# A change to a kernel

A Trainium2 kernel in raw Bass. Each change is traced through the code before it is run; then its result is given, and at the end why.

## The inputs

The reference program's inputs, by name, type and shape:

~~~text
x: float32 [625, 1024]
src: int32 [10000]
dst: int32 [10000]
L0_gnn_W: float32 [1024, 1024]
L0_gnn_b: float32 [1024]
L0_ffn_lin0_w: float32 [1024, 1024]
L0_ffn_lin0_b: float32 [1024]
L0_ffn_swi1_w1: float32 [1024, 1024]
L0_ffn_swi1_b1: float32 [1024]
L0_ffn_swi1_w2: float32 [1024, 1024]
L0_ffn_swi1_b2: float32 [1024]
L0_ffn_gate_w: float32 [8, 1024]
L0_ffn_exp_w1: float32 [8, 1024, 1024]
L0_ffn_exp_w3: float32 [8, 1024, 1024]
L0_ffn_exp_w2: float32 [8, 1024, 1024]
L0_ffn_sh_w1: float32 [1024, 2048]
L0_ffn_sh_w3: float32 [1024, 2048]
L0_ffn_sh_w2: float32 [2048, 1024]
L0_ffn_lin1_w: float32 [1024, 1024]
L0_ffn_lin1_b: float32 [1024]
L0_ffn_swi2_w1: float32 [1024, 1024]
L0_ffn_swi2_b1: float32 [1024]
L0_ffn_swi2_w2: float32 [1024, 1024]
L0_ffn_swi2_b2: float32 [1024]
~~~

## The kernel

This version passes the check below. Parts that the changes do not touch are left out, as marked.

~~~python
import concourse.bass as bass
from concourse import mybir
from contextlib import ExitStack
T = 625
D = 1024
EDGES = 10000
EXPERTS = 8
TOP = 4
P = 128
KC = D // P
TT = 125
# ... lines 12 to 17 stand in the diff
BIAS = 2048
CAP = 344
WIDTHS = (CAP, 332, 328, 324, 316, 312, 304, 296)
SLOT_TILES = [(0, P), (P, P), (2 * P, CAP - 2 * P)]
RING = 4
OV_SLOTS = P
OV_ROUNDS = -(-(T - WIDTHS[-1]) // OV_SLOTS)
OV_ALL = OV_ROUNDS * OV_SLOTS
UNITS_UP = 2 * KC
UNITS_EXPERT = 3 * KC
# ... lines 28 to 31 left out
U_EXP = U_SHA + UNITS_EXPERT
U_SHB = U_EXP + EXPERTS * UNITS_EXPERT
# ... lines 34 to 37 left out
def build(nc, x, src, dst, gnn_b, biases, gate, stream, out):
# ... lines 39 to 46 left out
    AX = mybir.AxisListType
# ... lines 48 to 52 left out
    with ctx:
        def sb(name, shape, dt):
            return ctx.enter_context(nc.sbuf_tensor(name, shape, dt))
        def sem(name):
            return ctx.enter_context(nc.semaphore(name))
        act_a = sb("act_a", [P, 2, NT * D], f32r)
        act_b = sb("act_b", [P, 2, NT * D], f32r)
        act_x = sb("act_x", [P, 2, NT * TP], f32r)
        rows = sb("rows", [P, NT, D], f32)
        gath = sb("gath", [P, 3 * D + 68], f32)
        yrow = sb("yrow", [P, 3, D], f32)
        raw = sb("raw", [P, RING, D], f32)
        w_hi = sb("w_hi", [P, RING, D], f32r)
        w_lo = sb("w_lo", [P, RING, D], f32r)
        silu = sb("silu", [P, TP], f32)
        prod = sb("prod", [P, 2, TP], f32)
        ident = sb("ident", [P, P], f32)
# ... lines 70 to 76 left out
        lg = sb("lg", [P, NT, EXPERTS], f32)
# ... lines 78 to 84 left out
        col1 = sb("col1", [P, NT], f32)
# ... lines 86 to 104 left out
        acc = ctx.enter_context(nc.psum_tensor("acc", [P, 8, 512], f32))
        TPB = 4
        def hl(t, n, w):
            return [t[:, s, 0:n * w].rearrange("p (k w) -> p k w", w=w) for s in range(2)]
        a_hi, a_lo = hl(act_a, KC, TP)
        b_hi, b_lo = hl(act_b, KC, TP)
        e_hi, e_lo = hl(act_x, KC, CAP)
        g_hi, g_lo = hl(act_b, KC, CAP)
        h_hi, h_lo = hl(act_b, NT, D)
# ... lines 114 to 123 stand in the diff
        OHR = 4
        oh_dst = scratch16[:, 0:OHR * 626].rearrange("p (s w) -> p s w", w=626)
        ones16 = scratch16[:, 5416:5416 + 126]
        oh_src = scratch16[:, OHR * 626:OHR * 626 + OHR * HT].rearrange("p (s w) -> p s w", w=HT)
        onehot = yr.bitcast(f16)[:, 0:2 * NT * CAP].rearrange("p (e i c) -> p e i c", e=2, i=NT)
        iota = yr.bitcast(f16)[:, 3776:3776 + TP]
# ... lines 130 to 146 left out
        def halves(t):
            return t.rearrange("p (h n) -> p h n", h=2)
# ... lines 149 to 160 left out
        stage_last = [pw[:, 960 + 128 * n:960 + 128 * n + TP - LAST] for n in range(2)]
        AGG = [(0, 0), (1, 0), (0, 1), (1, 1)] + [(r, q) for r in range(2, NT) for q in range(2)]
        def ysum(m):
            return rows[:, :, :].rearrange("p i d -> p (i d)")[:, m * TP:(m + 1) * TP]
        raw_loaded = [sem(f"raw_loaded{s}") for s in range(RING)]
        hi_split = sem("hi_split")
        lo_split = sem("lo_split")
        unit_done = sem("unit_done")
        const_ready = sem("const_ready")
        ident_zero = sem("ident_zero")
        tri_set = sem("tri_set")
        idx_loaded = sem("idx_loaded")
        x_loaded = [sem(f"x_loaded{i}") for i in range(NT)]
        small_loaded = sem("small_loaded")
        self_ready = sem("self_ready")
        onehot_ready = sem("onehot_ready")
# ... lines 177 to 216 left out
        class Stage:
            def __init__(self, name, base):
                self.base = base
                self.silu = sem(name + "_silu")
                self.prod = sem(name + "_prod")
                self.hi = sem(name + "_hi")
                self.lo = sem(name + "_lo")
# ... lines 224 to 227 left out
        shb = Stage("shb", U_SHB)
# ... lines 229 to 237 left out
        gate_split = sem("gate_split")
        gate_loaded = sem("gate_loaded")
        logits_summed = sem("logits_summed")
        logits_copied = sem("logits_copied")
# ... lines 242 to 258 left out
        yt_copied = sem("yt_copied")
# ... lines 260 to 288 left out
        ov_silu = sem("ov_silu")
# ... lines 290 to 292 left out
        ov_yt = sem("ov_yt")
# ... lines 294 to 302 left out
        def fullest(eng):
            eng.wait_ge(routed, 1)
            return eng.value_load(most_i[0:1, 0:1], min_val=0, max_val=T)
# ... lines 306 to 311 left out
        def _(sp):
# ... lines 313 to 332 left out
            with sp.Fori(0, EXPERTS) as r:
                expert = sp.value_load(order_i[0:1, bass.ds(r, 1)], min_val=0, max_val=EXPERTS - 1)
# ... lines 335 to 348 left out
        def split_hi(u, off):
            s = arrived(nc.scalar, u, off)
            nc.scalar.activation(w_hi[:, s, :], raw[:, s, :], ACT.Copy).then_inc(hi_split, 1)
        def split_lo(u, off):
# ... lines 353 to 357 left out
            for c0 in (0, D // 2):
                c = slice(c0, c0 + D // 2)
                last = nc.gpsimd.tensor_tensor(w_lo[:, s, c], raw[:, s, c], w_hi[:, s, c].bitcast(f32),
# ... lines 361 to 363 left out
        def _(pool):
# ... lines 365 to 371 left out
            pool.memset(ident[:, :], 0.0).then_inc(ident_zero, 1)
# ... lines 373 to 380 left out
            pool.tensor_copy(ident16[:, :], ident[:, :]).then_inc(self_ready, 1)
# ... lines 382 to 405 left out
            pool.affine_select(out=lower[:, :, :], in_=lower[:, :, :], compare_op=ALU.is_gt, fill=0.0,
                               base=0, pattern=[[1, EXPERTS], [-1, EXPERTS]],
# ... lines 408 to 492 left out
        def _(act):
# ... lines 494 to 516 left out
            def xt_high(i):
                for q in range(2):
                    n = 2 * i + q
                    act.wait_ge(xt_done, n + 1)
                    act.activation(a_hi[:, 4 * q:4 * q + 4, i * TT:(i + 1) * TT],
                                   acc[:, XB[n], 0:4 * TT].rearrange("p (k t) -> p k t", k=4),
                                   ACT.Copy).then_inc(xt_hi, 1)
# ... lines 524 to 532 left out
            def h_high(m):
                act.wait_ge(gnn_tp, 2 * m + 1)
                o = slice(m * P, (m + 1) * P)
                act.activation(h_hi[0:TT, 0:4, o], acc[0:TT, 5, :].rearrange("p (i d) -> p i d", d=P),
                               ACT.Copy).then_inc(gnn_hi, 1)
            def h_high_last(m):
                act.wait_ge(gnn_tp, 2 * m + 2)
                act.activation(h_hi[0:TT, 4, m * P:(m + 1) * P], acc[0:TT, H_LAST_BANK[m], 0:P],
                               ACT.Copy).then_inc(gnn_hi, 1)
# ... lines 542 to 544 left out
            for m in range(KC):
# ... lines 546 to 553 left out
                if m == 0:
                    for i in range(NT):
                        act.wait_ge(upper_ready, i + 1)
                        act.activation(counts[0:TT, i, HT:TP], upper_i[i % 2][0:TT, :],
                                       ACT.Copy).then_inc(high_copied, 1)
# ... lines 559 to 581 left out
            def ln_high(i):
                for q in range(2):
                    act.wait_ge(ln_tp, 2 * i + q + 1)
                    act.activation(a_hi[:, 4 * q:4 * q + 4, i * TT:(i + 1) * TT],
                                   acc[:, TPB + (2 * i + q) % 4, 0:500].rearrange("p (k t) -> p k t", k=4),
                                   ACT.Copy).then_inc(ln_hi, 1)
            def save_x1(i):
                act.dma_start(x1_dram[i * TT:(i + 1) * TT, :], rows[0:TT, i, :]).then_inc(x1_saved, 16)
            act.dma_start(gate_raw, gate).then_inc(gate_loaded, 16)
# ... lines 591 to 606 left out
            def linear_hi(st, o_hi, b, pairs):
                for m in range(KC):
                    split_hi(st.base, m + 3)
                    act.wait_ge(unit_done, st.base + m + 1)
                    act.activation(halves(o_hi[:, m, :]), acc_dense(pairs[m]), ACT.Identity,
                                   bias=bias[:, b, m:m + 1]).then_inc(st.hi, 1)
            def gated_pair(st, m, o_hi, b, last=False):
                if st.base + 2 * m + 3 < UNITS:
                    split_hi(st.base, 2 * m + 3)
                act.wait_ge(unit_done, st.base + 2 * m + 1)
                if m >= 1:
                    act.wait_ge(st.prod, m)
                kw = {} if b is None else {"bias": bias[:, b, m:m + 1]}
                act.activation(halves(silu[:, :]), acc_dense(0), ACT.Silu, **kw).then_inc(st.silu, 1)
                if st.base + 2 * m + 4 < UNITS:
                    split_hi(st.base, 2 * m + 4)
                if o_hi is not None:
                    act.wait_ge(st.prod, m + 1)
# ... lines 625 to 631 stand in the diff
            act.dma_start(h_rows_dram.rearrange("(i p) d -> p i d", p=TT), rows[0:TT, :, :]).then_inc(h_saved, 16)
            for m in range(KC):
                gated_pair(sha, m, b_hi, None)
                if m == 1:
                    act.wait_ge(shifted, 1)
                    act.activation(score[0:TT, :, :], lg[0:TT, :, :], ACT.Exp).then_inc(exped, 1)
            def expert_in_hi(e, m):
                act.wait_ge(xe_tp, e * KC + (m + 1))
                act.activation(e_hi[:, m, :], acc[:, TPB + 2 + m % 2, 0:CAP], ACT.Copy).then_inc(xe_hi, 1)
            for m in range(KC):
                split_hi(U_SHA + UNITS_UP, m + 3)
                act.wait_ge(unit_done, U_SHA + UNITS_UP + m + 1)
                if m == 0:
                    act.wait_ge(h_saved, 16)
                act.activation(halves(ysum(m)), acc_dense(m % 2), ACT.Copy).then_inc(sha_y, 1)
                expert_in_hi(0, m)
            def expert(e, nxt):
                base = e * UNITS_EXPERT + U_EXP
                for m in range(KC):
                    split_hi(base, 2 * m + 3)
                    act.wait_ge(unit_done, base + (2 * m + 1))
                    if m >= 1:
                        act.wait_ge(exp.prod, e * KC + m)
                    act.activation(silu[:, 0:CAP], acc[:, 2 * m % 4, 0:CAP], ACT.Silu).then_inc(exp.silu, 1)
                    split_hi(base, 2 * m + 4)
                    act.wait_ge(exp.prod, e * KC + (m + 1))
                    act.activation(g_hi[:, m, :], prod[:, m % 2, 0:CAP], ACT.Copy).then_inc(exp.hi, 1)
                for m in range(KC):
                    split_hi(base, UNITS_UP + m + 3)
                    act.wait_ge(unit_done, base + (UNITS_UP + m + 1))
                    if m >= 2:
                        act.wait_ge(y_tp, e * KC + (m - 1))
                    act.activation(prod[:, m % 2, 0:CAP], acc[:, m % 4, 0:CAP], ACT.Copy).then_inc(yt_copied, 1)
                    if nxt:
                        expert_in_hi(e + 1, m)
# ... lines 667 to 669 left out
            with act.If(fullest(act) > CAP):
                act.wait_ge(y_tp, EXPERTS * KC)
                with act.Fori(0, OV_ROUNDS) as c:
                    with act.Fori(0, EXPERTS) as e:
                        n = c * EXPERTS + e
                        own = act.value_load(order_i[0:1, bass.ds(e, 1)], min_val=0, max_val=EXPERTS - 1)
                        def load_unit(j, count):
                            act.dma_start(ov_raw, stream[bass.ds(own * UNITS_EXPERT + U_EXP + j, 1), :, :]
                                          .rearrange("u p n -> (u p) n")).then_inc(ov_loaded, 16)
                            act.wait_ge(ov_loaded, count * 16 + 16)
                            act.activation(w_hi[:, OVS, :], ov_raw, ACT.Copy).then_inc(ov_hi, 1)
                            act.wait_ge(ov_unit, count + 1)
                        act.wait_ge(ov_xt, n + 1)
                        for q in range(2):
                            act.activation(e_hi[:, 4 * q:4 * q + 4, 0:OV_SLOTS],
                                           acc[:, TPB + 1 + q, :].rearrange("p (k t) -> p k t", k=4),
                                           ACT.Copy).then_inc(ov_xhi, 1)
# ... lines 687 to 699 stand in the diff
            for m in range(KC):
                split_hi(U_SHB + UNITS_UP, m + 3)
                act.wait_ge(shb_sum, m + 1)
                act.activation(a_hi[:, m, :], prod[:, m % 2, :], ACT.Copy).then_inc(shb_dhi, 1)
# ... lines 704 to 721 left out
            store(0, 2, 7 * P, D)
            act.wait_ge(o_rows, 9)
            store(2, NT, 7 * P, D)
            act.wait_ge(out_saved, 5 * 32)
            act.wait_ge(x1_saved, 16 * NT)
        @block.vector
        def _(dve):
            def link(ins):
                chain[1] += 1
                ins.then_inc(chain[0], 1)
                dve.wait_ge(chain[0], chain[1])
            dve.wait_ge(idx_loaded, 32)
            dve.tensor_copy(dst_f[0:TT, :], idx_i[0:TT, 0:EC])
            link(dve.tensor_copy(src_f[0:TT, :], idx_i[0:TT, EC:2 * EC]))
            link(dve.tensor_scalar(src_v[0:TT, :], src_f[0:TT, :], float(HT), None, ALU.is_ge))
            link(dve.scalar_tensor_tensor(out=src_m[0:TT, :], in0=src_v[0:TT, :], scalar=-float(HT),
                                          in1=src_f[0:TT, :], op0=ALU.mult, op1=ALU.add))
            link(dve.tensor_scalar(src_v[0:TT, :], src_v[0:TT, :], float(BASE - 1), 1.0, ALU.mult, ALU.add))
# ... lines 740 to 753 left out
            def decode(g, i):
# ... lines 755 to 759 left out
                if g == 0:
                    if i >= 2:
                        dve.wait_ge(high_copied, i - 1)
                    dve.tensor_scalar(upper, v, 1.0 / BASE, -0.5 + 2.0 ** -6, ALU.mult,
                                      ALU.add).then_inc(upper_ready, 1)
                    dve.wait_ge(upper_ready, i + 1)
                    dve.scalar_tensor_tensor(out=low, in0=upper, scalar=-float(BASE), in1=v,
                                             op0=ALU.mult, op1=ALU.add).then_inc(banks_read, 1)
                else:
# ... lines 769 to 771 left out
                    dve.tensor_tensor(low, low, v, ALU.add).then_inc(banks_read, 1)
                    dve.scalar_tensor_tensor(out=high, in0=high, scalar=float(BIAS * len(GROUPS)), in1=upper,
                                             op0=ALU.add, op1=ALU.add).then_inc(counts_read, 1)
            def xt_low(i):
                for q in range(2):
# ... lines 777 to 779 left out
                    dve.tensor_tensor(a_lo[:, o[0], o[1]],
                                      acc[:, XB[n], 0:4 * TT].rearrange("p (k t) -> p k t", k=4),
                                      a_hi[:, o[0], o[1]].bitcast(f32), ALU.subtract).then_inc(xt_lo, 1)
            def h_low(m):
                dve.wait_ge(gnn_hi, 2 * m + 1)
                o = slice(m * P, (m + 1) * P)
                dve.tensor_tensor(h_lo[0:TT, 0:4, o], acc[0:TT, 5, :].rearrange("p (i d) -> p i d", d=P),
                                  h_hi[0:TT, 0:4, o].bitcast(f32), ALU.subtract).then_inc(gnn_lo, 1)
            def h_low_last(m):
                dve.wait_ge(gnn_hi, 2 * m + 2)
                o = slice(m * P, (m + 1) * P)
                dve.tensor_tensor(h_lo[0:TT, 4, o], acc[0:TT, H_LAST_BANK[m], 0:P], h_hi[0:TT, 4, o].bitcast(f32),
                                  ALU.subtract).then_inc(gnn_lo, 1)
            dve.memset(a_hi[:, :, T:TP].bitcast(f32), 0.0).then_inc(pads_zero, 1)
            dve.memset(a_lo[:, :, T:TP].bitcast(f32), 0.0).then_inc(pads_zero, 1)
# ... lines 795 to 798 left out
            dve.tensor_scalar(mv[0:TT, :, 1], sums[0:TT, 1, :], 1.0 / D, 1e-5, ALU.mult,
                              ALU.add).then_inc(var_ready, 1)
# ... lines 801 to 838 left out
            def counts_low(i):
                dve.wait_ge(counts_hi, i + 1)
                dve.scalar_tensor_tensor(out=c_lo[0:TT, i, :], in0=counts[0:TT, i, :], scalar=dis[0:TT, i:i + 1],
                                         in1=c_hi[0:TT, i, :].bitcast(f32), op0=ALU.mult,
                                         op1=ALU.subtract).then_inc(counts_lo, 1)
# ... lines 844 to 856 left out
            def gathered_rows(n):
# ... lines 858 to 860 left out
                dve.scalar_tensor_tensor(out=o, in0=acc[0:TT, n % 4, :], scalar=dis[0:TT, r:r + 1],
                                         in1=o, op0=ALU.mult, op1=ALU.add).then_inc(gnn_x1, 1)
                dve.wait_ge(gnn_x1, n + 1)
                return dve.bn_stats(stats[0:TT, r, q, :], o)
            def ln_normal(i):
                link(dve.bn_aggr(mv[0:TT, i, :], stats[0:TT, i, :, :].rearrange("p h s -> p (h s)")))
                dve.tensor_scalar(mv[0:TT, i, 1:2], mv[0:TT, i, 1:2], 1e-5, None, ALU.add).then_inc(ln_var, 1)
# ... lines 868 to 871 left out
                dve.tensor_scalar(grow[0:TT, i % 3, :], rows[0:TT, i, :], mv[0:TT, i, 0:1], rstd[0:TT, i:i + 1],
                                  ALU.subtract, ALU.mult).then_inc(ln_rows, 1)
            def ln_low(i):
                for q in range(2):
                    dve.wait_ge(ln_hi, 2 * i + q + 1)
                    o = slice(4 * q, 4 * q + 4), slice(i * TT, (i + 1) * TT)
                    dve.tensor_tensor(a_lo[:, o[0], o[1]],
                                      acc[:, TPB + (2 * i + q) % 4, 0:4 * TT].rearrange("p (k t) -> p k t", k=4),
                                      a_hi[:, o[0], o[1]].bitcast(f32), ALU.subtract).then_inc(ln_lo, 1)
# ... lines 881 to 904 left out
            def linear_lo(st, o_hi, o_lo, b, pairs):
                for m in range(KC):
                    dve.wait_ge(st.hi, m + 1)
                    dve.scalar_tensor_tensor(out=halves(o_lo[:, m, :]), in0=acc_dense(pairs[m]),
                                             scalar=bias[:, b, m:m + 1], in1=halves(o_hi[:, m, :].bitcast(f32)),
                                             op0=ALU.add, op1=ALU.subtract).then_inc(st.lo, 1)
            def gated_pair(st, m, o_hi, o_lo, b, tp=None):
                dve.wait_ge(unit_done, st.base + 2 * m + 2)
                dve.wait_ge(st.silu, m + 1)
                if tp is not None and m >= 2:
                    dve.wait_ge(tp, m - 1)
                if b is None:
                    dve.tensor_tensor(halves(prod[:, m % 2, :]), acc_dense(1), halves(silu[:, :]),
                                      ALU.mult).then_inc(st.prod, 1)
                else:
                    dve.scalar_tensor_tensor(out=halves(prod[:, m % 2, :]), in0=acc_dense(1),
                                             scalar=bias[:, b, m:m + 1], in1=halves(silu[:, :]),
                                             op0=ALU.add, op1=ALU.mult).then_inc(st.prod, 1)
                if o_lo is not None:
                    dve.wait_ge(st.hi, m + 1)
                    dve.tensor_tensor(o_lo[:, m, :], prod[:, m % 2, :], o_hi[:, m, :].bitcast(f32),
# ... lines 926 to 932 stand in the diff
                    dve.wait_ge(x1_saved, 16 * NT)
                dve.tensor_copy(rows[0:TT, 0:4, m * P:(m + 1) * P],
                                acc[0:TT, TPB + 2 * (m % 2), :].rearrange("p (i d) -> p i d", d=P))
                dve.tensor_copy(rows[0:TT, 4, m * P:(m + 1) * P], tp_tokens(m % 2, 4)).then_inc(h_copied, 1)
            for m in range(KC):
                gated_pair(swi1, m, a_hi, a_lo, B_S1B, h_tp)
                if m >= 1:
                    h_rows(m - 1)
            h_rows(KC - 1)
            def bc(ap, axis):
# ... lines 943 to 951 stand in the diff
                link(dve.reciprocal(col1[0:TT, :], col1[0:TT, :]))
                link(dve.tensor_tensor(score[0:TT, :, :], score[0:TT, :, :],
                                       col1[0:TT, :].unsqueeze(2).to_broadcast([TT, NT, EXPERTS]), ALU.mult))
                sj = score[0:TT, :, :].unsqueeze(2).to_broadcast([TT, NT, EXPERTS, EXPERTS])
                se = score[0:TT, :, :].unsqueeze(3).to_broadcast([TT, NT, EXPERTS, EXPERTS])
# ... lines 957 to 959 left out
                link(dve.tensor_tensor(cmp_eq[0:TT], cmp_eq[0:TT],
                                       lower[0:TT].unsqueeze(1).to_broadcast([TT, NT, EXPERTS, EXPERTS]), ALU.mult))
# ... lines 962 to 1032 left out
            def token_lists(q):
                dve.wait_ge(tok_done, q + 1)
                for e in range(2):
                    t = acc[:, TPB + 2, 4 * e:4 * e + 3]
                    c = 3 * (2 * q + e)
                    dve.tensor_copy(slot_tok[:, c:c + 2], t[:, 0:2])
                    last = dve.tensor_copy(slot_tok[0:CAP - 2 * P, c + 2:c + 3], t[0:CAP - 2 * P, 2:3])
                last.then_inc(tok_copied, 1)
            for m in range(KC):
# ... lines 1042 to 1048 stand in the diff
                    route_places()
                    slot_onehots(0)
                    route_rows()
                if 3 <= m <= 6:
# ... lines 1053 to 1055 left out
            def expert_in_lo(e, m):
                dve.wait_ge(xe_hi, e * KC + (m + 1))
                dve.tensor_tensor(e_lo[:, m, :], acc[:, TPB + 2 + m % 2, 0:CAP], e_hi[:, m, :].bitcast(f32),
                                  ALU.subtract).then_inc(xe_lo, 1)
# ... lines 1060 to 1067 left out
            def expert(e, nxt, prev=True):
                base = e * UNITS_EXPERT + U_EXP
                for m in range(KC):
                    dve.wait_ge(unit_done, base + (2 * m + 2))
                    dve.wait_ge(exp.silu, e * KC + (m + 1))
                    dve.tensor_tensor(prod[:, m % 2, 0:CAP], acc[:, (2 * m + 1) % 4, 0:CAP], silu[:, 0:CAP],
                                      ALU.mult).then_inc(exp.prod, 1)
                    dve.wait_ge(exp.hi, e * KC + (m + 1))
                    dve.tensor_tensor(g_lo[:, m, :], prod[:, m % 2, 0:CAP], g_hi[:, m, :].bitcast(f32),
                                      ALU.subtract).then_inc(exp.lo, 1)
                if prev:
                    dve.wait_ge(y_saved, e * (16 * 3))
                for m in range(KC):
                    if m >= 1:
                        y_rows(e, m - 1)
                    if nxt:
                        expert_in_lo(e + 1, m)
                y_rows(e, KC - 1)
# ... lines 1086 to 1089 left out
            def add_back(i):
                for k in range(TOP):
# ... lines 1092 to 1097 left out
                    else:
                        dve.wait_ge(back_used, TOP * i + k)
                        dve.scalar_tensor_tensor(out=sum_slot(i), in0=back_slot(k), scalar=w,
                                                 in1=sum_slot(i), op0=ALU.mult,
                                                 op1=ALU.add).then_inc(back_used, 1)
# ... lines 1103 to 1107 left out
            def add_to_sum(bank, i, q, done):
                y = ys[:, 4 * q:4 * q + 4, i * TT:(i + 1) * TT]
                return dve.tensor_tensor(y, y, acc[:, bank, 0:4 * TT].rearrange("p (k t) -> p k t", t=TT),
                                         ALU.add).then_inc(done, 1)
            with dve.If(fullest(dve) > CAP):
# ... lines 1113 to 1118 left out
                with dve.Fori(0, OV_ROUNDS) as c:
                    with dve.Fori(0, EXPERTS) as e:
                        n = c * EXPERTS + e
                        def low_part(count):
                            dve.wait_ge(ov_hi, count + 1)
                            dve.tensor_tensor(w_lo[:, OVS, :], ov_raw, w_hi[:, OVS, :].bitcast(f32),
                                              ALU.subtract).then_inc(ov_lo, 1)
# ... lines 1126 to 1131 left out
                        dve.tensor_copy(now_tok[:, 0:1], acc[:, TPB, 0:1]).then_inc(ov_tok_copied, 1)
                        for q in range(2):
                            dve.wait_ge(ov_xhi, n * 2 + (q + 1))
                            dve.tensor_tensor(e_lo[:, 4 * q:4 * q + 4, 0:OV_SLOTS],
                                              acc[:, TPB + 1 + q, :].rearrange("p (k t) -> p k t", k=4),
                                              e_hi[:, 4 * q:4 * q + 4, 0:OV_SLOTS].bitcast(f32),
                                              ALU.subtract).then_inc(ov_xlo, 1)
                        with dve.Fori(0, KC) as m:
                            low_part(n * UNITS_EXPERT + m * 2)
# ... lines 1141 to 1147 stand in the diff
                                  for t in (g_lo, g_hi)]
                            dve.tensor_tensor(at[0], prod[:, 0, 0:OV_SLOTS], at[1].bitcast(f32),
                                              ALU.subtract).then_inc(ov_glo, 1)
                        with dve.Fori(0, KC) as m:
                            low_part(n * UNITS_EXPERT + m + UNITS_UP)
                            dve.wait_ge(ov_yx, n * KC + m + 1)
                            dve.tensor_copy(ov_out[:, bass.ds(m * P, P)], acc[:, TPB + 3, 0:P]).then_inc(ov_y, 1)
                link(dve.tensor_tensor(ykey[0:TT, :, :], slot[0:TT, :, :], over_rows(own_last[0:TT, :]), ALU.subtract))
                dve.tensor_scalar(lg[0:TT, :, :], ykey[0:TT, :, :], 0.5, None, ALU.is_ge)
# ... lines 1157 to 1162 left out
                for n in range(NT * TOP):
# ... lines 1164 to 1168 left out
                    else:
                        dve.wait_ge(ov_used, n)
                        dve.scalar_tensor_tensor(out=ov_out[0:TT, :], in0=ov_in[0:TT, :], scalar=w,
                                                 in1=ov_out[0:TT, :], op0=ALU.mult, op1=ALU.add).then_inc(ov_used, 1)
# ... lines 1173 to 1184 left out
            for m in range(KC):
                dve.wait_ge(unit_done, U_SHB + UNITS_UP + m + 1)
                if m == 0:
                    dve.wait_ge(sum_used, 2 * NT)
                dve.tensor_tensor(halves(prod[:, m % 2, :]), acc_dense(m % 2), halves(ysum(m)),
                                  ALU.add).then_inc(shb_sum, 1)
                dve.wait_ge(shb_dhi, m + 1)
                dve.tensor_tensor(a_lo[:, m, :], prod[:, m % 2, :], a_hi[:, m, :].bitcast(f32),
                                  ALU.subtract).then_inc(shb_dlo, 1)
            linear_lo(lin1, b_hi, b_lo, B_LIN1, LIN1_PAIRS)
            def out_rows(m):
# ... lines 1196 to 1201 left out
                dve.tensor_tensor(r, tp_tokens(m % 2, 4), r, ALU.add).then_inc(o_rows, 1)
# ... lines 1203 to 1207 left out
            def last_product(h):
                n = slice(h * HT, (h + 1) * HT)
                dve.scalar_tensor_tensor(out=prod[:, 1, n], in0=acc[:, 2 + h, 0:HT], scalar=bias[:, B_S2B, KC - 1:KC],
                                         in1=silu[:, n], op0=ALU.add, op1=ALU.mult).then_inc(swi2.prod, 1)
            def last_rows(h, i0, i1):
                dve.wait_ge(o_tp, KC + h)
                r = rows[0:TT, i0:i1, D - P:D]
                dve.tensor_tensor(r, acc[0:TT, 6 + h, 0:(i1 - i0) * P].rearrange("p (i d) -> p i d", d=P), r,
                                  ALU.add).then_inc(o_rows, 1)
            dve.wait_ge(swi2.silu, KC)
            dve.wait_ge(o_tp, KC - 2)
            dve.wait_ge(last_half, 1)
            last_product(0)
            last_rows(0, 0, 2)
            dve.wait_ge(unit_done, UNITS)
            last_product(1)
            last_rows(1, 2, NT)
        @block.tensor
        def _(pe):
            pe.wait_ge(const_ready, 7 + EXPERTS)
            outs = [acc[0:TT, i, 0:HT] for i in range(NT)]
            def open_counts(g):
                if g >= 1:
                    pe.wait_ge(banks_read, NT * g)
                for i in range(NT):
                    pe.matmul(outs[i], ones16[0:1, 0:TT], below[0:1, 0:HT], start=True, stop=False)
            def batch(it, closes=False):
                for s in range(OHR):
                    pe.wait_ge(onehot_ready, it * OHR + (s + 1))
                    ends = closes and s == OHR - 1
                    for i in range(NT):
                        last = pe.matmul(outs[i], oh_dst[0:TT, s, i * TT:(i + 1) * TT],
# ... lines 1240 to 1252 left out
            def products(outs, hi, lo, x_hi, x_lo, first, last):
                for w, xs_ in ((hi, x_hi), (hi, x_lo), (lo, x_hi)):
                    for h, o in enumerate(outs):
                        ins = pe.matmul(o, w, xs_[h], start=(first and w is hi and xs_ is x_hi),
                                        stop=(last and w is lo))
                return ins
            def unit(u, off, x_hi, x_lo, banks, width, ready=None):
                s = off % RING
                if isinstance(u, int):
                    pe.wait_ge(hi_split, u + off + 1)
                    pe.wait_ge(lo_split, u + off + 1)
                else:
# ... lines 1265 to 1286 stand in the diff
                unit(u, off, x_hi, x_lo, (2 * (off % 2), 2 * (off % 2) + 1), HT, ready)
            def both(hi, lo):
                def ready(k):
                    pe.wait_ge(hi, k + 1)
                    pe.wait_ge(lo, k + 1)
                return ready
            def to_rows(src_t, pair, done):
                for i in range(NT):
                    b = TPB + 2 * pair + (i == 4)
# ... lines 1296 to 1305 left out
            def h_turn_last(m):
# ... lines 1307 to 1309 left out
                pe.transpose(acc[0:TT, H_LAST_BANK[m], 0:P], stage_last[m % 2][:, 0:TT],
                             ident[:, :]).then_inc(gnn_tp, 1)
# ... lines 1312 to 1320 left out
            def gnn_unit(m):
# ... lines 1322 to 1330 left out
                half_unit(U_GNN, m, a_hi, a_lo, GNN_BANKS[0], 0, turn_last).then_inc(gnn_half, 1)
                pe.wait_ge(gnn_copy, 2 * m)
                half_unit(U_GNN, m, a_hi, a_lo, GNN_BANKS[1], 1, turn_first).then_inc(unit_done, 1)
# ... lines 1334 to 1344 left out
            half_unit(U_GNN, 0, a_hi, a_lo, GNN_BANKS[0], 0).then_inc(gnn_half, 1)
# ... lines 1346 to 1352 left out
            half_unit(U_GNN, 0, a_hi, a_lo, GNN_BANKS[1], 1).then_inc(unit_done, 1)
# ... lines 1354 to 1408 left out
            def linear(st, x_hi, x_lo, first_ready, freed):
                for m in range(KC):
                    if m >= 2:
                        pe.wait_ge(st.lo, m - 1)
# ... lines 1413 to 1425 stand in the diff
                    if after is not None:
                        after(m)
            pe.wait_ge(ln_lo, 2 * 3)
            pe.wait_ge(gnn_x1, len(AGG) - 1)
            half_unit(U_LIN0, 0, a_hi, a_lo, 0, 0)
            half_unit(U_LIN0, 1, a_hi, a_lo, 2, 0)
            ln_turn(4)
            pe.wait_ge(ln_lo, 2 * 4)
            half_unit(U_LIN0, 2, a_hi, a_lo, 6, 0)
            pe.wait_ge(ln_lo, 2 * NT)
            pe.wait_ge(gnn_x1, len(AGG))
            half_unit(U_LIN0, 0, a_hi, a_lo, 1, 1).then_inc(unit_done, 1)
            half_unit(U_LIN0, 1, a_hi, a_lo, 3, 1).then_inc(unit_done, 1)
            half_unit(U_LIN0, 2, a_hi, a_lo, 7, 1).then_inc(unit_done, 1)
            for m in range(3, KC):
                if m >= 4:
                    pe.wait_ge(lin0.lo, m - 3)
# ... lines 1443 to 1448 left out
            gated(swi1, b_hi, b_lo, both(lin0.hi, lin0.lo), lambda m: h_turn(m - 1) if m >= 1 else None,
                  lambda: pe.wait_ge(lin0.lo, KC - 1))
            h_turn(KC - 1)
            def sha_extra(m):
# ... lines 1453 to 1469 stand in the diff
                    for i in range(NT + 1):
                        o = acc[0:TT, TPB + 1, i * EXPERTS:(i + 1) * EXPERTS]
                        for j in range(min(i, NT - 1) + 1):
                            w = tri[0:TT, :] if j == i else full16[0:TT, 0:TT]
# ... lines 1474 to 1501 left out
            for m in range(KC):
                if m >= 2:
                    pe.wait_ge(sha_y, m - 1)
                elif m == 0:
                    pe.wait_ge(sha.silu, KC)
# ... lines 1507 to 1512 left out
            def turn_y(e, m):
                pe.wait_ge(yt_copied, e * KC + (m + 1))
# ... lines 1515 to 1520 left out
            def expert(e, nxt):
                base = e * UNITS_EXPERT + U_EXP
                def in_ready(k):
                    pe.wait_ge(xe_hi, e * KC + (k + 1))
                    pe.wait_ge(xe_lo, e * KC + (k + 1))
                def hidden_ready(k):
                    pe.wait_ge(exp.hi, e * KC + (k + 1))
                    pe.wait_ge(exp.lo, e * KC + (k + 1))
                for j in range(UNITS_UP):
                    m = j // 2
                    if m >= 2:
                        pe.wait_ge(exp.silu if j % 2 == 0 else exp.prod, e * KC + (m - 1))
                    unit(base, j, e_hi, e_lo, (j % 4,), WIDTHS[e], in_ready if j == 0 else None)
                for m in range(KC):
                    if m >= 4:
                        pe.wait_ge(yt_copied, e * KC + (m - 3))
                    elif m == 0:
                        pe.wait_ge(exp.silu, e * KC + KC)
                    elif m == 1:
                        pe.wait_ge(exp.prod, e * KC + KC)
                    unit(base, UNITS_UP + m, g_hi, g_lo, (m % 4,), WIDTHS[e], hidden_ready if m == 0 else None)
                    if m >= 1:
# ... lines 1543 to 1552 stand in the diff
                    pe.wait_ge(back_used, TOP * (i + 1))
                    for q in range(2):
                        if i >= 1:
                            pe.wait_ge(sum_used, 2 * (i - 1) + q + 1)
                        elif q == 0:
                            pe.wait_ge(y_copied, EXPERTS * KC)
                        for k in range(4):
                            last = pe.transpose(acc[:, TPB + q, k * TT:(k + 1) * TT],
# ... lines 1561 to 1567 stand in the diff
                    pe.wait_ge(ov_lo, count + 1)
                    for k in range(KC):
                        last = products([acc[:, bank, 0:OV_SLOTS]], w_hi[:, OVS, k * P:(k + 1) * P],
                                        w_lo[:, OVS, k * P:(k + 1) * P], [x_hi[:, k, 0:OV_SLOTS]],
                                        [x_lo[:, k, 0:OV_SLOTS]], k == 0, k == KC - 1)
                    last.then_inc(ov_unit, 1)
                with pe.Fori(0, OV_ROUNDS) as c:
                    with pe.Fori(0, EXPERTS) as e:
                        n = c * EXPERTS + e
                        pe.wait_ge(ov_oh, n + 1)
                        for i in range(NT):
                            last = pe.matmul(acc[:, TPB, 0:1], ov_onehot[0:TT, i, :], tok_id[0:TT, i:i + 1],
                                             start=(i == 0), stop=(i == NT - 1))
                        last.then_inc(ov_tok, 1)
                        pe.wait_ge(ov_gathered, n * 16 + 16)
                        for k in range(KC):
                            last = pe.transpose(acc[:, TPB + 1 + k // 4, (k % 4) * P:(k % 4) * P + P],
                                                ov_in[:, k * P:(k + 1) * P], ident[:, :])
# ... lines 1586 to 1596 stand in the diff
                    pe.wait_ge(ov_used, TOP * (i + 1))
                    for q in range(2):
                        if i >= 1:
                            pe.wait_ge(ov_added, 2 * (i - 1) + q + 1)
                        for k in range(4):
                            last = pe.transpose(acc[:, TPB + 1 + q, k * TT:(k + 1) * TT],
                                                ov_out[0:TT, (4 * q + k) * P:(4 * q + k + 1) * P],
# ... lines 1604 to 1611 stand in the diff
                elif m == 0:
                    pe.wait_ge(shb.silu, KC)
                else:
                    pe.wait_ge(shb.prod, KC)
                dense(U_SHB + UNITS_UP, m, b_hi, b_lo, both(shb.hi, shb.lo) if m == 0 else None)
            linear(lin1, a_hi, a_lo, both(shb_dhi, shb_dlo), lambda: pe.wait_ge(shb_sum, KC - 1))
# ... lines 1618 to 1622 left out
            for m in range(KC - 1):
                if m >= 1:
                    pe.wait_ge(swi2.silu, m)
                else:
                    pe.wait_ge(lin1.lo, KC - 1)
# ... lines 1628 to 1643 left out
            pe.wait_ge(swi2.silu, KC - 1)
# ... lines 1645 to 1649 left out
def kernel(**inputs):
# ... lines 1651 to 1659 left out
    parts = [units(g["gnn_W"].T), units(g["ffn_lin0_w"]), pairs(g["ffn_swi1_w1"], g["ffn_swi1_w2"])]
    halves = []
# ... lines 1662 to 1688 left out
~~~

## The check

Each version is built for the chip and then run in the instruction-level simulator with its race detector on. The run must end, and the outputs must be finite and agree with the reference within bounds. A version can fail by a data race, a semaphore race, a deadlock, NaN or inf, wrong values, a read of memory that it has not written, or a refusal by the build. The simulator fills memory that was never written with NaN and refuses most reads of bytes that still belong to an earlier tile.

## Change 1, to the kernel above

~~~diff
--- before.py
+++ after.py
@@ -12,6 +12,7 @@
 NT = T // TT
 HT = 314
 TP = 2 * HT
+HL = T - HT + 1
 EC = EDGES // TT
 GROUPS = (40, 40)
 BASE = 5120
@@ -114,10 +115,11 @@
         c_hi, c_lo = hl(act_x, NT, TP)
         counts = gath[:, 0:NT * TP].rearrange("p (i w) -> p i w", w=TP)
         grow = gath[:, 0:3 * D].rearrange("p (s d) -> p s d", d=D)
+        GW = 2 * EXPERTS
         gate_raw = yrow[:, 0, :]
-        gate_hi = act_x[:, 0, 0:D]
-        gate_lo = act_x[:, 1, 0:D]
-        logits_t = gath[0:EXPERTS, D:D + TP]
+        gate_cols = gate_raw.rearrange("p (k n) -> p k n", n=P)[:, :, 0:EXPERTS]
+        gate_both = act_x[:, 0, 0:KC * GW].rearrange("p (k n) -> p k n", n=GW)
+        logits_t = gath[0:GW, D:D + TP]
         stats = silu[:, 0:NT * 12].rearrange("p (i h s) -> p i h s", i=NT, h=2)
         yr = yrow[:, :, :].rearrange("p s d -> p (s d)")
         scratch16 = yr.bitcast(bf16)
@@ -625,7 +627,7 @@
                     act.activation(o_hi[:, m, :], prod[:, m % 2, :], ACT.Copy).then_inc(st.hi, 1)
             linear_hi(lin0, b_hi, B_LIN0, LIN0_PAIRS)
             act.wait_ge(gate_loaded, 16)
-            act.activation(gate_hi, gate_raw, ACT.Copy).then_inc(gate_split, 1)
+            act.activation(gate_both[:, :, 0:EXPERTS], gate_cols, ACT.Copy).then_inc(gate_split, 1)
             for m in range(KC):
                 gated_pair(swi1, m, a_hi, B_S1A)
             act.wait_ge(h_copied, KC)
@@ -687,13 +689,13 @@
                         with act.Fori(0, KC) as m:
                             load_unit(m * 2, n * UNITS_EXPERT + m * 2)
                             load_unit(m * 2 + 1, n * UNITS_EXPERT + m * 2 + 1)
-                            act.activation(silu[:, 0:OV_SLOTS], acc[:, 0, 0:OV_SLOTS], ACT.Silu).then_inc(ov_silu, 1)
+                            act.activation(silu[:, 0:OV_SLOTS], acc[:, 2, 0:OV_SLOTS], ACT.Silu).then_inc(ov_silu, 1)
                             act.wait_ge(ov_prod, n * KC + m + 1)
                             act.activation(g_hi[:, bass.ds(m, 1), 0:OV_SLOTS].rearrange("p m t -> p (m t)"),
                                            prod[:, 0, 0:OV_SLOTS], ACT.Copy).then_inc(ov_ghi, 1)
                         with act.Fori(0, KC) as m:
                             load_unit(m + UNITS_UP, n * UNITS_EXPERT + m + UNITS_UP)
-                            act.activation(prod[:, 1, 0:OV_SLOTS], acc[:, 0, 0:OV_SLOTS], ACT.Copy).then_inc(ov_yt, 1)
+                            act.activation(prod[:, 1, 0:OV_SLOTS], acc[:, 2, 0:OV_SLOTS], ACT.Copy).then_inc(ov_yt, 1)
                 act.wait_ge(ov_added, 2 * NT)
             for m in range(KC):
                 gated_pair(shb, m, b_hi, None)
@@ -926,7 +928,8 @@
                                       ALU.subtract).then_inc(st.lo, 1)
             linear_lo(lin0, b_hi, b_lo, B_LIN0, LIN0_PAIRS)
             dve.wait_ge(gate_split, 1)
-            dve.tensor_tensor(gate_lo, gate_raw, gate_hi.bitcast(f32), ALU.subtract).then_inc(gate_split, 1)
+            dve.tensor_tensor(gate_both[:, :, EXPERTS:GW], gate_cols, gate_both[:, :, 0:EXPERTS].bitcast(f32),
+                              ALU.subtract).then_inc(gate_split, 1)
             def h_rows(m):
                 dve.wait_ge(h_tp, m + 1)
                 if m == 0:
@@ -943,9 +946,12 @@
                 return ap.unsqueeze(axis)
             def route_scores():
                 dve.wait_ge(logits_done, 1)
-                lo = acc[0:TT, TPB + 2, 0:NT * EXPERTS].rearrange("p (i e) -> p i e", e=EXPERTS)
-                link(dve.tensor_reduce(col1[0:TT, :], lo, AX.X, ALU.max))
-                dve.tensor_tensor(lg[0:TT, :, :], lo, col1[0:TT, :].unsqueeze(2).to_broadcast([TT, NT, EXPERTS]),
+                parts = acc[0:TT, TPB + 2, 0:NT * GW].rearrange("p (i e) -> p i e", e=GW)
+                link(dve.tensor_copy(lg[0:TT, :, :], parts[:, :, 0:EXPERTS]))
+                link(dve.tensor_tensor(lg[0:TT, :, :], lg[0:TT, :, :], parts[:, :, EXPERTS:GW], ALU.add))
+                link(dve.tensor_reduce(col1[0:TT, :], lg[0:TT, :, :], AX.X, ALU.max))
+                dve.tensor_tensor(lg[0:TT, :, :], lg[0:TT, :, :],
+                                  col1[0:TT, :].unsqueeze(2).to_broadcast([TT, NT, EXPERTS]),
                                   ALU.subtract).then_inc(shifted, 1)
                 dve.wait_ge(exped, 1)
                 link(dve.tensor_reduce(col1[0:TT, :], score[0:TT, :, :], AX.X, ALU.add))
@@ -1042,7 +1048,7 @@
                 gated_pair(sha, m, b_hi, b_lo, None)
                 if m == 0:
                     dve.wait_ge(logits_summed, 1)
-                    dve.tensor_copy(halves(logits_t), acc[0:EXPERTS, TPB:TPB + 2, 0:HT]).then_inc(logits_copied, 1)
+                    dve.tensor_copy(halves(logits_t), acc[0:GW, TPB:TPB + 2, 0:HT]).then_inc(logits_copied, 1)
                 if m == 1:
                     route_scores()
                 if m == 2:
@@ -1141,7 +1147,7 @@
                             low_part(n * UNITS_EXPERT + m * 2 + 1)
                             dve.wait_ge(ov_unit, n * UNITS_EXPERT + m * 2 + 2)
                             dve.wait_ge(ov_silu, n * KC + m + 1)
-                            dve.tensor_tensor(prod[:, 0, 0:OV_SLOTS], acc[:, 1, 0:OV_SLOTS], silu[:, 0:OV_SLOTS],
+                            dve.tensor_tensor(prod[:, 0, 0:OV_SLOTS], acc[:, 3, 0:OV_SLOTS], silu[:, 0:OV_SLOTS],
                                               ALU.mult).then_inc(ov_prod, 1)
                             dve.wait_ge(ov_ghi, n * KC + m + 1)
                             at = [t[:, bass.ds(m, 1), 0:OV_SLOTS].rearrange("p m t -> p (m t)")
@@ -1265,22 +1271,24 @@
                     pe.wait_ge(hi_split, u + (off + 1))
                     pe.wait_ge(lo_split, u + (off + 1))
                 for h, b in enumerate(banks):
+                    n = HL if h == 1 else width
                     for k in range(KC):
                         if ready is not None and h == 0:
                             ready(k)
-                        xx = [[t[:, k, h * width:(h + 1) * width]] for t in (x_hi, x_lo)]
-                        last = products([acc[:, b, 0:width]], w_hi[:, s, k * P:(k + 1) * P],
+                        xx = [[t[:, k, h * width:h * width + n]] for t in (x_hi, x_lo)]
+                        last = products([acc[:, b, 0:n]], w_hi[:, s, k * P:(k + 1) * P],
                                         w_lo[:, s, k * P:(k + 1) * P], xx[0], xx[1], k == 0, k == KC - 1)
                 last.then_inc(unit_done, 1)
             def half_unit(u, off, x_hi, x_lo, bank, h, between=None):
                 s = off % RING
+                n = (HT, HL)[h]
                 pe.wait_ge(hi_split, u + off + 1)
                 pe.wait_ge(lo_split, u + off + 1)
                 for k in range(KC):
                     if between is not None:
                         between(k)
-                    xx = [[t[:, k, h * HT:(h + 1) * HT]] for t in (x_hi, x_lo)]
-                    last = products([acc[:, bank, 0:HT]], w_hi[:, s, k * P:(k + 1) * P],
+                    xx = [[t[:, k, h * HT:h * HT + n]] for t in (x_hi, x_lo)]
+                    last = products([acc[:, bank, 0:n]], w_hi[:, s, k * P:(k + 1) * P],
                                     w_lo[:, s, k * P:(k + 1) * P], xx[0], xx[1], k == 0, k == KC - 1)
                 return last
             def dense(u, off, x_hi, x_lo, ready=None):
@@ -1413,13 +1421,14 @@
                     elif m == 0:
                         freed()
                     dense(st.base, m, x_hi, x_lo, first_ready if m == 0 else None)
-            def gated(st, x_hi, x_lo, first_ready, after=None, freed=None):
+            def gated(st, x_hi, x_lo, first_ready, after=None, freed=None, begun=False):
                 for m in range(KC):
                     if m >= 1:
                         pe.wait_ge(st.silu, m)
                     elif freed is not None:
                         freed()
-                    dense(st.base, 2 * m, x_hi, x_lo, first_ready if m == 0 else None)
+                    if m >= 1 or not begun:
+                        dense(st.base, 2 * m, x_hi, x_lo, first_ready if m == 0 else None)
                     if m >= 1:
                         pe.wait_ge(st.prod, m)
                     dense(st.base, 2 * m + 1, x_hi, x_lo)
@@ -1453,17 +1462,18 @@
                 if m == 0:
                     pe.wait_ge(gate_split, 2)
                     pe.wait_ge(h_copied, KC)
-                    outs = [acc[:, TPB + h, 0:HT] for h in range(2)]
                     for k in range(KC):
-                        xx = [[t[:, k, h * HT:(h + 1) * HT] for h in range(2)] for t in (a_hi, a_lo)]
-                        last = products(outs, gate_hi[:, k * P:(k + 1) * P], gate_lo[:, k * P:(k + 1) * P],
-                                        xx[0], xx[1], k == 0, k == KC - 1)
+                        for t in (a_hi, a_lo):
+                            for h, n in enumerate((HT, HL)):
+                                last = pe.matmul(acc[0:GW, TPB + h, 0:n], gate_both[:, k, :],
+                                                 t[:, k, h * HT:h * HT + n], start=(k == 0 and t is a_hi),
+                                                 stop=(k == KC - 1 and t is a_lo))
                     last.then_inc(logits_summed, 1)
                 if m == 1:
                     pe.wait_ge(logits_copied, 1)
                     for i in range(NT):
-                        last = pe.transpose(acc[0:TT, TPB + 2, i * EXPERTS:(i + 1) * EXPERTS],
-                                            logits_t[:, i * TT:(i + 1) * TT], ident[0:EXPERTS, 0:EXPERTS])
+                        last = pe.transpose(acc[0:TT, TPB + 2, i * GW:(i + 1) * GW],
+                                            logits_t[:, i * TT:(i + 1) * TT], ident[0:GW, 0:GW])
                     last.then_inc(logits_done, 1)
                 if m == 2:
                     pe.wait_ge(mask_ready, 1)
@@ -1543,10 +1553,15 @@
                         turn_y(e, m - 1)
                     if nxt:
                         expert_in(e + 1, m)
+                if not nxt:
+                    pe.wait_ge(yt_copied, e * KC + KC - 2)
+                    dense(U_SHB, 0, a_hi, a_lo)
                 turn_y(e, KC - 1)
             pe.wait_ge(sha_y, KC)
-            for e in range(EXPERTS):
-                expert(e, e < EXPERTS - 1)
+            for e in range(EXPERTS - 1):
+                expert(e, True)
+            over = fullest(pe)
+            expert(EXPERTS - 1, False)
             def shb_extra(m):
                 if 2 <= m < NT + 2:
                     i = m - 2
@@ -1561,7 +1576,7 @@
                                                 sum_slot(i)[:, (4 * q + k) * P:(4 * q + k + 1) * P],
                                                 ident[0:TT, 0:TT])
                         last.then_inc(sum_tp, 1)
-            with pe.If(fullest(pe) > CAP):
+            with pe.If(over > CAP):
                 pe.wait_ge(y_copied, EXPERTS * KC)
                 pe.wait_ge(yt_copied, EXPERTS * KC)
                 def ov_products(count, bank, x_hi, x_lo):
@@ -1586,11 +1601,11 @@
                         last.then_inc(ov_xt, 1)
                         with pe.Fori(0, KC) as m:
                             pe.wait_ge(ov_xlo, n * 2 + 2)
-                            ov_products(n * UNITS_EXPERT + m * 2, 0, e_hi, e_lo)
-                            ov_products(n * UNITS_EXPERT + m * 2 + 1, 1, e_hi, e_lo)
+                            ov_products(n * UNITS_EXPERT + m * 2, 2, e_hi, e_lo)
+                            ov_products(n * UNITS_EXPERT + m * 2 + 1, 3, e_hi, e_lo)
                         with pe.Fori(0, KC) as m:
                             pe.wait_ge(ov_glo, n * KC + KC)
-                            ov_products(n * UNITS_EXPERT + m + UNITS_UP, 0, g_hi, g_lo)
+                            ov_products(n * UNITS_EXPERT + m + UNITS_UP, 2, g_hi, g_lo)
                             pe.wait_ge(ov_yt, n * KC + m + 1)
                             pe.transpose(acc[:, TPB + 3, 0:P], prod[:, 1, 0:OV_SLOTS], ident[:, :]).then_inc(ov_yx, 1)
                 for i in range(NT):
@@ -1604,8 +1619,7 @@
                                                 ident[0:TT, 0:TT])
                         last.then_inc(ov_sum, 1)
                 pe.wait_ge(ov_added, 2 * NT)
-            pe.wait_ge(yt_copied, EXPERTS * KC)
-            gated(shb, a_hi, a_lo, None, shb_extra)
+            gated(shb, a_hi, a_lo, None, shb_extra, begun=True)
             for m in range(KC):
                 if m >= 2:
                     pe.wait_ge(shb_sum, m - 1)
~~~

### Trace

1. Hunks in order.
 - `HL = T - HT + 1` = 625 - 314 + 1 = 312.
 - Gate aliases: `GW` = 16, `gate_cols` [128,8,8] of `yrow`, `gate_both` = 128 elements of `act_x[:,0]`, `logits_t` 16 partitions of `gath`.
 - ACT gate split writes `gate_both[:, :, 0:8]`.
 - ACT overflow reads move from bank 0 to bank 2.
 - DVE gate low part goes to columns 8:16.
 - `route_scores`: PSUM bank 6, 80 columns, `lg`, `col1`.
 - Logit copy: 16 partitions of banks 4 and 5.
 - DVE overflow read: bank 1 to bank 3.
 - `unit` and `half_unit`: second half 312 columns.
 - `gated`: new `begun`.
 - `sha_extra`: combined gate matmuls, 16-row transposes.
 - PE `expert`: `dense(U_SHB, 0)` before the final `turn_y`; `fullest(pe)` moved.
 - Overflow products to banks 2 and 3; `pe.wait_ge(yt_copied, EXPERTS * KC)` removed before `gated(shb...)`.

2. Narrow half. Half 1 covers input columns 314 to 625 inclusive. Real tokens end at 624, so all 311 real ones plus pad 625 are computed. Does any matmul or row transpose consume columns 626 or 627? `unit` and `half_unit` read to 314+312 = 626 exclusive; token transposes use `i * TT` up to 624. The pads never reach a real token.

3. The evacuations are not narrowed: `acc_dense` with `halves(silu[:, :])` takes 314 columns per bank, so columns 312 and 313 of the odd bank hold older content. Is that content written? For banks 4 to 7, `acc[:, TPB + (2 * i + q) % 4, 0:500]` from the layer-norm turn fills columns 0:500 on all partitions. For banks 0 to 3, the counts and `acc[0:TT, n % 4, :]` fill partitions 0 to 124. Partitions 125 to 127 of banks 1 and 3 depend on `XB`, `GNN_BANKS` and turns whose lines are left out. If nothing filled them, the first lin0 read would meet NaN in pad columns. From expert 0 on, `WIDTHS[0]` = 344 columns fill all four banks. The printed lines neither establish nor exclude an earlier writer, so this stays a risk.

4. Do stale values create a race? The earlier writer is PE or an access that the bank's existing release waits already order before the new half, and the read follows `unit_done`. No new unordered pair arises. The sequence `linear_lo` subtracts the same stale column, without feedback into PSUM.

5. Gate split. `gate_cols` takes the first 8 of each 128-column block, the rows formerly used as output partitions 0 to 7. ACT writes columns 0:8, increments `gate_split` to 1; DVE waits 1, writes 8:16, increments to 2; PE waits 2. All 16 columns per k are written before the read. The area lies inside the former `gate_hi`, so its reuse ordering with `c_hi` and `e_hi` is the old one.

6. Gate products. For k=0, t=`a_hi`: start on banks 4 and 5, separately. k=0, t=`a_lo`: no start, so it adds. k=7, t=`a_lo`: stop. Rows 0:8 hold hi*(a_hi+a_lo), rows 8:16 lo*(a_hi+a_lo), including a tiny lo*lo term. 314 and 312 fp32 fit the 512 of one bank, as the Trainium skill's PSUM page requires. Only one start occurs in each bank, so no group's bits are cleared by another.

7. Logit copy: reads [16,2,314]; bank 5 columns 312 and 313 on partitions 0:16 were filled by layer-norm and h turns. `logits_t` partitions 8 to 15 share the columns and waits of 0 to 7; its writer is this copy, `logits_copied` orders PE. Transposes: [16,125] to [125,16], identity [16,16], last output columns 64:80. Column 624 is the last token read.

8. `route_scores`: copy hi part, link, add with one PSUM input plus SBUF `lg`. The VectorE limit in the PSUM page, at most one tensor input from PSUM, is met. Each dependent op follows a `link` wait. The final in-place subtraction has identical input and output patterns. ACT reads `lg` after `shifted`. Sum of parts equals the logit.

9. Early shb unit. At e=7 PE has issued `turn_y(7,6)` and then waits `yt_copied` ≥ 56+6 = 62, meaning ACT copies m=0..5 are done. Their banks m%4 are m=4 bank 0, m=5 bank 1. Copies m=6 and 7 read banks 2 and 3. The new unit writes banks 0 and 1, so it does not collide. Its inputs `a_hi`, `a_lo` are next overwritten after `shb_sum`.

10. Can it hang? `split_hi(base, 16+m+3)` gives offset 24 at m=5, slot 0. ACT at m=5 needs `unit_done` for m=5 and `y_tp` ≥ 56+4, both issued already. At m=7 it needs `y_tp` ≥ 62, satisfied by `turn_y(7,5)`. The wait for 62 is therefore reached without the final turn. GpSimd's schedule of `split_lo` is left out; a lookahead matching ACT's would suffice.

11. Removed wait. Does `dense(U_SHB, 1)` overwrite banks 2 and 3 while ACT reads m=6 or 7? `turn_y(7,7)` waits `yt_copied` ≥ 56+8 = 64 on PE before it. That closes it, and on the overflow path the explicit wait remains too.

12. Early `unit_done` = U_SHB+1 may release ACT's `gated_pair(shb, 0)`. ACT reaches it after the last yt copy and the overflow block; it writes `silu`, whose last expert reader finished by `exp.prod`. DVE's write of `prod[:,0]` waits U_SHB+2, issued after `turn_y(7,7)`; TensorE matmuls complete in program order per the tensor page, so PE's read of `prod` is over.

13. Overflow. Banks 0 and 1 must survive. Products use 2, 3 and 2; ACT reads 2, DVE reads 3, ACT's yt reads 2; transposes use bank 4 upward. Each reader was moved with its writer. Presplit shb weights are offsets 24, 25, 26 in slots 0 to 2, and unit 24 is consumed before the block.

14. `begun=True` skips only m=0's even unit; m=1 waits `shb.silu` ≥ 1 and then issues unit 2 into banks 0 and 1. Counts stay one per unit. `fullest(pe)` waits `routed` ≥ 1, which the first gathers for experts already presuppose; the value is used once in the `If`.

15. The riskiest new access is the evacuation of columns 312 and 313 in the odd banks. Their non-use by matmuls (step 2) closes the value question, while the first contents on partitions 125 to 127 remain unproven. The early shb unit is closed by the waits for 62 and 64. The forecast is a pass, with NaN from the pads as the main alternative.

Verdict before the run: it passes the check (chance of passing: 77 in 100).

### Result

The version read memory that it had not written, or went out of bounds.

~~~text
RuntimeError: Attempt to read data for psum tensor acc (id: 1) accessed memory that's partially uninitialized
~~~

## Trying a fix

Steps 3 and 15 found it: `acc` is the partially uninitialized tensor, likely columns 312 and 313 of an odd-half bank, partitions 125 to 127. `half_unit` serves the printed first GNN and lin0 units, so its second half must write all `HT` columns; `unit` can stay at `HL`.

~~~diff
--- before.py
+++ after.py
@@ -1282,5 +1282,5 @@
             def half_unit(u, off, x_hi, x_lo, bank, h, between=None):
                 s = off % RING
-                n = (HT, HL)[h]
+                n = HT
                 pe.wait_ge(hi_split, u + off + 1)
                 pe.wait_ge(lo_split, u + off + 1)
~~~

The half units again write 314 columns on 128 partitions of `GNN_BANKS[1]` and banks 1, 3 and 7, reading pads that were zeroed; the layer-norm turns cover bank 5. Later narrow units then leave old but written columns. No count or wait changes. The risks are a left-out first user of a bank through `unit`, and a race around the early shb unit that this fault hid; both look small. Chance of passing: 82 in 100.

The patched version passed the check.

The run confirms that full-width half units leave no unwritten bytes to be read; it does not show which bank, columns or partitions failed, and the patched version was not run on a chip. "Must write all `HT` columns" is too strong, since any earlier writer would do. The bank and partitions were guessed from left-out lines. The patch cures the read but gives up the narrowing in `half_unit`; evacuating only `HL` columns is another place to mend, which was not run and would also need every later read of those pad columns in SBUF to be narrowed or given a writer.

## Why change 1 failed

In this kernel, where all of PSUM is the one tensor `acc`, the check allows a read of PSUM only where every byte it takes has an earlier writer, whatever is done with the value. `linear_hi`, `gated_pair` and their VectorE counterparts read 314 columns through `acc_dense(...)`. Before the change each unit wrote all 314 columns on 128 partitions just before that read. The GNN units go through `half_unit` too, before lin0, and the lines that read their outputs are left out, so the read that was refused may be one of those.

By the code, the values land in pad columns 626 and 627, which the narrowed matmuls no longer read and the printed token transposes never read. On a chip the leftovers would therefore stay in the pads, so the objection appears to be the checker's only (not run).

The trace in hindsight. Step 3 found the place and wrote "this stays a risk", yet step 15 forecast a pass. It took the non-use of the pads to close "the value question", though the check fails on the read itself. The printed counts and aggregation outputs in banks 0 to 3 reach only 125 partitions, which was reason to rate the risk higher. The pass of the patched version, where only the half units are full width again, bears this out.

Step 3 also counts the layer-norm turns as cover for banks 4 to 7; those turns come after the GNN units and cannot cover a read of GNN outputs. Step 4 takes an earlier writer for granted, which the failed run refutes for some bytes, and says that existing waits order it without naming one. Step 7 asserts that bank 5 columns 312 and 313 were filled on partitions 0:16. The printed `[0:TT, 5, :]` reads of four 128-column blocks support that, but the step cites turns whose lines are left out. The counts of step 10 are right: `y_tp` ≥ 60 at m=5 and ≥ 62 at m=7. Step 13's reasoning on the overflow banks stands.

To carry over. When a matmul's output is narrowed in PSUM, compare its new width with every evacuation of that bank and find, for all partitions read, an earlier writer of the columns dropped through the same tensor (bytes that still belong to an earlier tile do not serve), or narrow the read as well; that the values are never used does not satisfy a check on the read.
